# A change to a kernel

A Trainium2 kernel in raw Bass. Each change is traced through the code before it is run; then its result is given, and at the end why.

## The inputs

From the reference program:

~~~python
kernel_name = 'mk_perceiver_d1_seqx_r2_b2b66c'
~~~

The reference program's inputs, by name, type and shape:

~~~text
x: float32 [1, 256, 512]
ctx_1024: float32 [1, 25088, 512]
L0_xattn_Wq: float32 [512, 512]
L0_xattn_Wk: float32 [512, 512]
L0_xattn_Wv: float32 [512, 512]
L0_xattn_Wo: float32 [512, 512]
L0_attn_Wqk: float32 [512, 1024]
L0_attn_bqk: float32 [1024]
L0_attn_Wv: float32 [512, 512]
L0_attn_bv: float32 [512]
L0_attn_Wn: float32 [512, 16]
L0_attn_bn: float32 [16]
L0_attn_Wo: float32 [512, 512]
L0_attn_bo: float32 [512]
L0_ffn_w1_w: float32 [2048, 512]
L0_ffn_w1_s: float32 [2048]
L0_ffn_w2_w: float32 [2048, 512]
L0_ffn_w2_s: float32 [2048]
L0_ffn_h1_w: float32 [2048, 2048]
L0_ffn_h1_s: float32 [2048]
L0_ffn_h2_w: float32 [2048, 2048]
L0_ffn_h2_s: float32 [2048]
L0_ffn_w3_w: float32 [512, 2048]
L0_ffn_w3_s: float32 [512]
~~~

## The kernel

This version passes the check below. Parts that the changes do not touch are left out, as marked.

~~~python
from contextlib import ExitStack
import numpy as np
import concourse.bass as bass
from concourse import mybir
F32 = mybir.dt.float32
F32R = mybir.dt.float32r
BF16 = mybir.dt.bfloat16
ALU = mybir.AluOpType
ACT = mybir.ActivationFunctionType
P = 128
L = 256
E = 512
S = 25088
H = 16
D = E // H
HID = 2048
KE = E // P
KH = HID // P
LT = L // P
HG = P // D
G = H // HG
CH = 512
NC = S // CH
TC = CH // P
EPS = 1e-5
UNIT = KH * P
# ... lines 27 to 51 stand in the diff
        def sb(name, shape, dt=F32):
            return stack.enter_context(nc.sbuf_tensor(name, shape, dt))
        def sem(name):
            return stack.enter_context(nc.semaphore(name))
        wk_hi, wk_lo = sb("wk_hi", [P, KE, E], F32R), sb("wk_lo", [P, KE, E], F32R)
        wv_hi, wv_lo = sb("wv_hi", [P, KE, E], F32R), sb("wv_lo", [P, KE, E], F32R)
        raw = sb("ctx_raw", [P, KE, CH])
        c_hi, c_lo = sb("c_hi", [P, 2, KE, CH], F32R), sb("c_lo", [P, 2, KE, CH], F32R)
        kst = sb("k_stack", [P, 2, HG, G, CH], F32R)
        qst = sb("q_stack", [P, HG, G, L], F32R)
        v = sb("v", [P, 2, E])
        probs = sb("probs", [P, 2, G, HG * L])
        stats, mv = sb("ln_stats", [P, LT, 6]), sb("ln_mv", [P, LT, 4])
        zeros = sb("zeros", [P, 512], BF16)
        piece, piece_hi = sb("piece", [P, 2, PIECE]), sb("piece_hi", [P, PIECE], F32R)
        rest = sb("rest", [P, PIECE])
        exact, zero, unused = keep["exact"], sb("zero", [P, 1]), sb("unused", [P, 1])
        oT, wo_sb = v[:, :, :].rearrange("p a n -> p (a n)").rearrange("p (g l) -> p g l", g=G), raw
        wk_raw = probs[:, 0, 0:2, :].rearrange("p a b -> p (a b)").rearrange("p (k n) -> p k n", k=KE)
        wv_raw = probs[:, 0, 2:4, :].rearrange("p a b -> p (a b)").rearrange("p (k n) -> p k n", k=KE)
        wq_raw = probs[:, 1, 2:4, :].rearrange("p a b -> p (a b)").rearrange("p (k n) -> p k n", k=KE)
        x_sb = probs[:, 1, 0, :].rearrange("p (a n) -> p a n", a=LT)
        xn = probs[:, 1, 1, :].rearrange("p (a n) -> p a n", a=LT)
        xnT = v[:, :, :].rearrange("p a n -> p (a n)").rearrange("p (k l) -> p k l", k=KE)
        sc = [stack.enter_context(nc.psum_tensor(f"sc{i}", [P, HG * L], F32)) for i in range(2)]
        kp = stack.enter_context(nc.psum_tensor("kp", [P, CH], F32))
        vp = stack.enter_context(nc.psum_tensor("vp", [P, E], F32))
        acc = stack.enter_context(nc.psum_tensor("acc", [P, G, L], F32))
        x_loaded, wq_loaded, wo_loaded = sem("x_loaded"), sem("wq_loaded"), sem("wox_loaded")
        wk_loaded, wv_loaded, ctx_loaded = sem("wk_loaded"), sem("wv_loaded"), sem("ctx_loaded")
# ... lines 82 to 92 stand in the diff
        scan_ready, piece_rounded, piece_used = sem("scan_ready"), sem("piece_rounded"), sem("piece_used")
        rest_compared, exact_counted = sem("rest_compared"), sem("exact_counted")
        o_saved, o_projected, x1_ready = sem("o_saved"), sem("o_projected"), sem("x1_ready")
        block = stack.enter_context(nc.Block())
        x_rows = x[0].rearrange("(a p) n -> p a n", p=P)
# ... lines 98 to 104 stand in the diff
            def flags(c):
                return c == 0, c + 1 < NC, c + 2 < NC, c + 3 < NC, False
            one(0, 0, *flags(0))
            with engine.Fori(0, LOOPED // 2) as i:
                one(i * 2 + 1, 1, False, True, True, True, True)
                one(i * 2 + 2, 0, False, True, True, True, True)
            for c in range(LOOPED + 1, NC):
                one(c, c % 2, *flags(c))
# ... lines 113 to 125 stand in the diff
            def one(c, par, first, k_next, split_next, load_next, looped):
                if load_next:
                    sp.wait_ge(ctx_split, c + 3)
                    sp.dma_start(raw[:], ctxT[c + 3]).then_inc(ctx_loaded, 16)
                if looped:
                    for n in range(2, TC + 2):
                        u = c - 1 if n < TC else c % UNITS
                        sp.wait_ge(piece_used, c * TC + (n - 2 - TC + 1))
                        sp.dma_start(piece[:, n % 2, :], w_all[u][:, n % TC * PIECE:(n % TC + 1) * PIECE]
                                     ).then_inc(piece_loaded[n % 2], 16)
            chunks(sp, one)
            sp.wait_ge(ctx_split, NC)
# ... lines 138 to 163 stand in the diff
                    pool.wait_ge(piece_loaded[t % 2], u * (TC // 2 * 16) + (t // 2 + 1) * 16)
                    nc.gpsimd.tensor_tensor(piece_hi[:], piece[:, t % 2, :], zero[:].to_broadcast([P, PIECE]), ALU.add
                                            ).then_inc(piece_rounded, 1)
                    pool.wait_ge(piece_rounded, n + 1)
                    nc.gpsimd.tensor_tensor(rest[:], piece[:, t % 2, :], f32(piece_hi[:]),
                                            ALU.subtract).then_inc(piece_used, 1)
                    pool.wait_ge(piece_used, n + 1)
                    nc.gpsimd.tensor_tensor(unused[:], zero[:], zero[:], ALU.add)
                    nc.gpsimd.tensor_scalar(rest[:], rest[:], 0.0, None, ALU.is_equal).then_inc(rest_compared, 1)
                    pool.wait_ge(rest_compared, n + 1)
                    nc.gpsimd.tensor_tensor(exact[:], exact[:], rest[:], ALU.add).then_inc(exact_counted, 1)
# ... lines 175 to 182 stand in the diff
                    nc.scalar.activation(kst[0:D, par, j, g, :], source[D * j:D * (j + 1), :],
                                         ACT.Copy).then_inc(k_hi, 1)
            def sigmoid(n, tile, t, g, first):
                act.wait_ge(scores_ready, n + 1)
                if not (first and t < 2):
                    act.wait_ge(probs_used, tile - 1)
                nc.scalar.activation(probs[:, t % 2, g, :], sc[g % 2][:], ACT.Sigmoid).then_inc(probs_ready, 1)
            def rounded(hi, source, loaded, count, done):
                act.wait_ge(loaded, count)
                nc.scalar.activation(hi, source, ACT.Copy).then_inc(done, 1)
            rounded(wk_hi[:], wk_raw, wk_loaded, 16, wk_hi_done)
            rounded(c_hi[:, 0, :, :], raw[:], ctx_loaded, 16, ctx_hi)
            rounded(wv_hi[:], wv_raw, wv_loaded, 16, wv_hi_done)
            act.wait_ge(q_made, 1)
            for j in range(HG):
# ... lines 198 to 205 stand in the diff
                    for g in (0, 1):
                        sigmoid(tile * G + g, tile, t, g, first)
                    if k_next:
                        k_rows(tile + TC, 1 - par, t, kp[:])
# ... lines 210 to 220 stand in the diff
                dve.wait_ge(ctx_hi, c + 1)
                nc.vector.tensor_tensor(c_lo[:, par, :, :], raw[:], f32(c_hi[:, par, :, :]),
                                        ALU.subtract).then_inc(ctx_split, 1)
            def k_rest(u, par, g, source):
                for j in range(HG):
# ... lines 226 to 233 stand in the diff
                    dve.wait_ge(probs_used, m - 1)
                nc.vector.tensor_copy(v[:, buf, :], vp[:]).then_inc(v_ready, 1)
            dve.wait_ge(xnT_made, 1)
            nc.vector.tensor_copy(xnT, sc[1][:].rearrange("p (k l) -> p k l", k=KE)).then_inc(xnT_ready, 1)
            dve.wait_ge(wk_hi_done, 1)
            nc.vector.tensor_tensor(wk_lo[:], wk_raw, f32(wk_hi[:]), ALU.subtract).then_inc(wk_split, 1)
            dve.wait_ge(ctx_hi, 1)
            nc.vector.tensor_tensor(c_lo[:, 0, :, :], raw[:], f32(c_hi[:, 0, :, :]), ALU.subtract).then_inc(ctx_split, 1)
            for j in range(HG):
                dve.wait_ge(q_hi, j + 1)
                nc.vector.scalar_tensor_tensor(out=qst[2 * D:3 * D, j, :, :], in0=q_of(j), scalar=SCALE,
                                               in1=f32(qst[0:D, j, :, :]), op0=ALU.mult,
                                               op1=ALU.subtract).then_inc(q_lo, 1)
            for g in range(G):
                k_rest(g, 0, g, k_first[g])
            v_out(0, 0, False)
            def one(c, par, first, k_next, split_next, load_next, looped):
                for t in range(TC):
                    tile = c * TC + t
                    if t == TC - 1 and split_next:
                        dve.wait_ge(v_made, tile + 1)
                        split_chunk(c + 2, par)
                    if k_next:
                        k_rest(tile + TC, 1 - par, t, kp[:])
                    if k_next or t < TC - 1:
                        v_out(tile + 1, (t + 1) % 2, not (first and t == 0))
            chunks(dve, one)
            dve.wait_ge(probs_used, NC * TC)
            for g in range(G):
                nc.vector.tensor_copy(oT[:, g, :], acc[:, g, :]).then_inc(o_saved, 1)
            dve.wait_ge(x_loaded, 32)
            for a, projected in enumerate((kp, vp)):
                dve.wait_ge(o_projected, a + 1)
                nc.vector.tensor_tensor(x1[:, a, :], x1[:, a, :], projected[:], ALU.add).then_inc(x1_ready, 1)
            dve.wait_ge(x1_ready, LT)
# ... lines 269 to 277 stand in the diff
                    last = nc.tensor.transpose(sc[1][:, k * L + a * P:k * L + (a + 1) * P],
                                               xn[:, a, k * P:(k + 1) * P], ident[:])
            last.then_inc(xnT_made, 1)
            pe.wait_ge(wq_loaded, 16)
            pe.wait_ge(xnT_ready, 1)
            for g in range(G):
                for k in range(KE):
                    last = nc.tensor.matmul(sc[0][:, g * L:(g + 1) * L], wq_raw[:, k, g * P:(g + 1) * P],
                                            xnT[:, k, :], start=k == 0, stop=k == KE - 1)
            last.then_inc(q_made, 1)
            def k_project(u, par, g, to, free):
                if free:
                    pe.wait_ge(k_lo, u * HG)
                n = 0
                for w, c in ((wk_hi, c_hi), (wk_lo, c_hi), (wk_hi, c_lo)):
                    for k in range(KE):
                        last = nc.tensor.matmul(to, w[:, k, g * P:(g + 1) * P], c[:, par, k, :],
                                                start=n == 0, stop=n == 3 * KE - 1)
                        n += 1
                last.then_inc(k_made, 1)
            def v_project(m, par, t, free):
                if free:
                    pe.wait_ge(v_ready, m)
                n = 0
                for c, w in ((c_hi, wv_hi), (c_hi, wv_lo), (c_lo, wv_hi)):
                    for k in range(KE):
                        last = nc.tensor.matmul(vp[:], c[:, par, k, t * P:(t + 1) * P], w[:, k, :],
                                                start=n == 0, stop=n == 3 * KE - 1)
                        n += 1
                last.then_inc(v_made, 1)
            def scores(n, par, t, g, free):
                if free:
                    pe.wait_ge(probs_ready, n - 1)
                for j in range(HG):
                    last = nc.tensor.matmul(sc[g % 2][:, j * L:(j + 1) * L],
                                            kst[0:3 * D, par, j, g, t * P:(t + 1) * P],
                                            qst[0:3 * D, j, g, :], start=True, stop=True)
                last.then_inc(scores_ready, 1)
            def weigh(tile, t):
                pe.wait_ge(v_ready, tile + 1)
                for g in range(G):
                    pe.wait_ge(probs_ready, tile * G + g + 1)
                    for j in range(HG):
                        h = g * HG + j
                        last = nc.tensor.matmul(acc[D * j:D * (j + 1), g, :], v[:, t % 2, h * D:(h + 1) * D],
                                                probs[:, t % 2, g, j * L:(j + 1) * L], start=False, stop=False,
                                                skip_group_check=True)
                last.then_inc(probs_used, 1)
            pe.wait_ge(wk_split, 1)
# ... lines 327 to 351 stand in the diff
                        v_project(tile + 1, par if ahead else 1 - par, ahead, True)
                    weigh(tile, t)
            chunks(pe, one)
            pe.wait_ge(wo_loaded, 16)
            for a, to in enumerate((kp, vp)):
                for g in range(G):
                    pe.wait_ge(o_saved, g + 1)
                    last = nc.tensor.matmul(to[:], oT[:, g, a * P:(a + 1) * P], wo_sb[:, g, :],
                                            start=g == 0, stop=g == G - 1)
                last.then_inc(o_projected, 1)
def self_attention(nc, wqk, bqk, wv, bv, wn, bn, wo, bo, w_all, keep):
    ident, x1, x2, xT_psum = keep["ident"], keep["x1"], keep["x2"], keep["xT_psum"]
    raw, raw_loaded, w_hi, w_lo = keep["raw"], keep["raw_loaded"], keep["w_hi"], keep["w_lo"]
    w_rounded, w_split = keep["w_rounded"], keep["w_split"]
    SW = L + P
    with ExitStack() as stack:
        def sb(name, shape, dt=F32):
            return stack.enter_context(nc.sbuf_tensor(name, shape, dt))
        def sem(name):
            return stack.enter_context(nc.semaphore(name))
        wqk_sb, wv_sb, wo_sb = sb("wqk_sb", [P, KE, 2 * E]), sb("wvs_sb", [P, KE, E]), sb("wos_sb", [P, KE, E])
        wn_sb, bqk_sb = sb("wn_sb", [P, KE, H]), sb("bqk_sb", [P, 2 * KE])
        bv_sb, bo_sb, bn_sb, bn_neg = sb("bv_sb", [P, E]), sb("bo_sb", [P, E]), sb("bn_sb", [H, 1]), sb("bn_neg", [H, 1])
        xn, xnT = sb("xn1", [P, LT, E]), sb("xn1T", [P, KE, L])
        qT, kT, v = sb("qT", [P, G, L]), sb("kT", [P, G, L]), sb("vs", [P, LT, E])
        n_inv, heads, n_rows = sb("n_inv", [H, L]), sb("heads", [H, G, P]), sb("n_rows", [P, G, L])
        ones, inexact, differs = sb("ones", [P, 1]), sb("inexact", [P, 1]), sb("differs", [P, PIECE])
        mask, st, cT = sb("mask", [P, SW]), sb("st", [P, H, SW]), sb("cT", [P, G, L])
        stats, mv = sb("ln2_stats", [P, LT, 6]), sb("ln2_mv", [P, LT, 4])
        qk_p = [stack.enter_context(nc.psum_tensor(f"qk_p{i}", [P, 2, L], F32)) for i in range(2)]
        st_p = stack.enter_context(nc.psum_tensor("st_p", [P, HG, 512], F32))
        cx_p = xT_psum[:, :, :].rearrange("p a n -> p (a n)").rearrange("p (g l) -> p g l", g=G)
        v_p, rows_p = st_p[:, 0:LT, :], st_p[:, LT:2 * LT, :].rearrange("p b n -> p (b n)").rearrange("p (g l) -> p g l", g=G)
        n_p = qk_p[1][0:H, 0, :]
        wqk_loaded, wv_loaded, bias_loaded, wo_loaded = (
            sem(n) for n in ("wqk_ld", "wvs_ld", "bias_ld", "wos_ld"))
        mask_one, heads_one, heads_step, const_ready = (
            sem("mask_one"), sem("heads_one"), sem("heads_step"), sem("const2_ready"))
        chain, var_ready, sd_ready, xn_ready = sem("chain2"), sem("var2"), sem("sd2"), sem("xn2_ready")
        xT_made, xT_ready, v_made, v_ready = sem("xT_made"), sem("xT_ready"), sem("vs_made"), sem("vs_ready")
        n_made, bn_ready, n_ready, rows_made, rows_ready = (
            sem("n_made"), sem("bn_ready"), sem("n_ready"), sem("rows_made"), sem("rows_ready"))
        qk_made, q_ready, k_ready = sem("qk_made"), sem("qs_ready"), sem("ks_ready")
        st_made, st_ready, cx_made, cx_ready = sem("st_made"), sem("st_ready"), sem("cx_made"), sem("cx_ready")
        differs_ready, inexact_ready = sem("differs_ready"), sem("inexact_ready")
        ones_ready, inexact_made = sem("ones_ready"), sem("inexact_made")
        x1b_ready, out_made, x2_ready = sem("x1b_ready"), sem("out_made"), sem("x2_ready")
        block = stack.enter_context(nc.Block())
        @block.sync
        def _(sp):
            sp.dma_start(wv_sb[:], wv).then_inc(wv_loaded, 16)
            sp.dma_start(wn_sb[:], wn).then_inc(bias_loaded, 16)
            sp.dma_start(bqk_sb[:], bqk).then_inc(bias_loaded, 16)
            sp.dma_start(bn_sb[:], bn).then_inc(bias_loaded, 16)
            sp.dma_start(bv_sb[:], bv.partition_broadcast(P)).then_inc(bias_loaded, 16)
            sp.dma_start(bo_sb[:], bo.partition_broadcast(P)).then_inc(bias_loaded, 16)
            sp.dma_start(wqk_sb[:], wqk).then_inc(wqk_loaded, 16)
            sp.dma_start(wo_sb[:], wo).then_inc(wo_loaded, 16)
            for q in range(RING):
                sp.dma_start(raw[:, q, :], w_all[q]).then_inc(raw_loaded[q], 16)
        @block.gpsimd
        def _(pool):
            nc.gpsimd.memset(ones[:], 1.0).then_inc(ones_ready, 1)
            nc.gpsimd.memset(heads[:], 1.0).then_inc(heads_one, 1)
            nc.gpsimd.memset(mask[:], 1.0).then_inc(mask_one, 1)
            pool.wait_ge(heads_one, 1)
            nc.gpsimd.affine_select(out=heads[:], in_=heads[:], compare_op=ALU.is_ge, fill=0.0, base=0,
                                    pattern=[[P, G], [1, P]], channel_multiplier=-D).then_inc(heads_step, 1)
            pool.wait_ge(heads_step, 1)
            nc.gpsimd.affine_select(out=heads[:], in_=heads[:], compare_op=ALU.is_ge, fill=0.0, base=D - 1,
                                    pattern=[[-P, G], [-1, P]], channel_multiplier=D).then_inc(const_ready, 1)
            pool.wait_ge(mask_one, 1)
            for at in (0, L):
                nc.gpsimd.affine_select(out=mask[:, at:at + P], in_=mask[:, at:at + P], compare_op=ALU.is_ge,
                                        fill=0.0, base=0, pattern=[[1, P]],
# ... lines 427 to 437 stand in the diff
                nc.scalar.activation(qT[:, g, :], qk_p[g % 2][:, 0, :], ACT.Identity,
                                     bias=bqk_sb[:, g:g + 1]).then_inc(q_ready, 1)
# ... lines 440 to 451 stand in the diff
                dve.wait_ge(xT_made, a + 1)
                nc.vector.tensor_copy(xnT[:, :, a * P:(a + 1) * P],
                                      xT_psum[:, a, :].rearrange("p (k l) -> p k l", k=KE)).then_inc(xT_ready, 1)
            for a in range(LT):
                nc.vector.tensor_tensor(x1[:, a, :], x1[:, a, :], bo_sb[:], ALU.add).then_inc(x1b_ready, 1)
            for a in range(LT):
                dve.wait_ge(v_made, a + 1)
                nc.vector.tensor_tensor(v[:, a, :], v_p[:, a, :], bv_sb[:], ALU.add).then_inc(v_ready, 1)
            def keys(g):
                dve.wait_ge(q_ready, g + 1)
                nc.vector.tensor_scalar_add(kT[:, g, :], qk_p[g % 2][:, 1, :],
                                            bqk_sb[:, KE + g:KE + g + 1]).then_inc(k_ready, 1)
            def masked(g):
                dve.wait_ge(st_made, g + 1)
                nc.vector.tensor_tensor(st[:, g * HG:(g + 1) * HG, :], st_p[:, :, 0:SW],
                                        mask[:].unsqueeze(1).to_broadcast([P, HG, SW]), ALU.mult).then_inc(st_ready, 1)
            def weighed(g):
                dve.wait_ge(cx_made, g + 1)
                nc.vector.tensor_tensor(cT[:, g, :], cx_p[:, g, :], n_rows[:, g, :], ALU.mult).then_inc(cx_ready, 1)
            def w_rest(q):
                dve.wait_ge(w_rounded, q + 1)
                nc.vector.tensor_tensor(w_lo[:, q, :], raw[:, q, :], f32(w_hi[:, q, :]),
                                        ALU.subtract).then_inc(w_split, 1)
# ... lines 475 to 482 left out
            nc.vector.tensor_scalar(differs[:], keep["exact"][:], float(PIECES), None,
# ... lines 484 to 489 left out
            w_rest(0)
            masked(3)
            w_rest(1)
            dve.wait_ge(cx_made, 2)
            weighed(0)
            weighed(1)
            dve.wait_ge(cx_made, G)
            weighed(2)
            weighed(3)
            dve.wait_ge(x1b_ready, LT)
            for a in range(LT):
# ... lines 501 to 510 stand in the diff
                for a in range(LT):
                    pe.wait_ge(xn_ready, done + a + 1)
                    for k in range(KE):
                        last = nc.tensor.transpose(xT_psum[:, a, k * P:(k + 1) * P],
                                                   xn[:, a, k * P:(k + 1) * P], ident[:])
                    last.then_inc(xT_made, 1)
            transposed(0)
            pe.wait_ge(wv_loaded, 16)
            for a in range(LT):
                pe.wait_ge(xT_ready, a + 1)
                for k in range(KE):
                    last = nc.tensor.matmul(v_p[:, a, :], xnT[:, k, a * P:(a + 1) * P], wv_sb[:, k, :],
                                            start=k == 0, stop=k == KE - 1)
                last.then_inc(v_made, 1)
            pe.wait_ge(bias_loaded, 16 * 5)
            for k in range(KE):
                last = nc.tensor.matmul(n_p, wn_sb[:, k, :], xnT[:, k, :], start=k == 0, stop=k == KE - 1)
            last.then_inc(n_made, 1)
            pe.wait_ge(wqk_loaded, 16)
            def queries_keys(g):
# ... lines 531 to 535 left out
                for b in range(2):
                    for k in range(KE):
                        last = nc.tensor.matmul(qk_p[g % 2][:, b, :], wqk_sb[:, k, b * E + g * P:b * E + (g + 1) * P],
                                                xnT[:, k, :], start=k == 0, stop=k == KE - 1)
                last.then_inc(qk_made, 1)
            def scores(g):
# ... lines 542 to 545 left out
                else:
                    pe.wait_ge(v_ready, LT)
                    pe.wait_ge(rows_ready, 1)
                for j in range(HG):
                    rows = slice(D * j, D * (j + 1))
                    nc.tensor.matmul(st_p[:, j, 0:L], kT[rows, g, 0:P], qT[rows, g, :], start=True, stop=True)
                    last = nc.tensor.matmul(st_p[:, j, L:SW], kT[rows, g, P:L], qT[rows, g, P:L],
                                            start=True, stop=True)
                last.then_inc(st_made, 1)
            def weigh(g):
                pe.wait_ge(st_ready, g + 1)
                for s in range(LT):
                    for j in range(HG):
                        h = g * HG + j
                        last = nc.tensor.matmul(cx_p[D * j:D * (j + 1), g, s * P:L], v[:, s, h * D:(h + 1) * D],
                                                st[:, h, s * L:s * L + L - s * P], start=s == 0, stop=s == LT - 1)
# ... lines 562 to 565 left out
            for g in range(G):
# ... lines 567 to 581 left out
            pe.wait_ge(st_ready, G)
            nc.tensor.matmul(st_p[0:1, 0, 0:1], inexact[:], ones[:], start=True, stop=True).then_inc(inexact_made, 1)
            pe.wait_ge(wo_loaded, 16)
            pe.wait_ge(q_ready, G)
            pe.wait_ge(k_ready, G)
            for g in range(G):
                pe.wait_ge(cx_ready, g + 1)
                for a in range(LT):
                    last = nc.tensor.matmul(qk_p[a][:], cT[:, g, a * P:(a + 1) * P], wo_sb[:, g, :],
                                            start=g == 0, stop=g == G - 1)
                    if g == G - 1:
                        last.then_inc(out_made, 1)
            transposed(LT)
# ... lines 595 to 605 left out
def units(engine, one):
# ... lines 607 to 615 left out
def mlp(nc, w_all, scales, s3, out, keep):
    x2, xT_psum, raw, raw_loaded = keep["x2"], keep["xT_psum"], keep["raw"], keep["raw_loaded"]
    w_hi, w_lo, w_rounded, w_split = keep["w_hi"], keep["w_lo"], keep["w_rounded"], keep["w_split"]
    with ExitStack() as stack:
        def sb(name, shape, dt=F32):
            return stack.enter_context(nc.sbuf_tensor(name, shape, dt))
        def sem(name):
            return stack.enter_context(nc.semaphore(name))
# ... lines 624 to 629 left out
        py = [stack.enter_context(nc.psum_tensor(f"py{i}", [P, E], F32)) for i in range(LT)]
        scales_loaded, stored = sem("scales_ld"), sem("stored")
        sums_ready, act_ready, hf_ready = sem("sums_ready"), sem("act_ready"), sem("hf_ready")
        h_rounded, h_ready = sem("h_rounded"), sem("h_ready")
        x_rounded, x_split, y_step, y_ready = sem("x_rounded"), sem("x_split"), sem("y_step"), sem("y_ready")
        y_made = sem("y_made")
        block = stack.enter_context(nc.Block())
        @block.sync
        def _(sp):
            for i, s in enumerate(scales):
                sp.dma_start(scale[:, i, :], s).then_inc(scales_loaded, 16)
            sp.dma_start(s3_sb[:], s3.partition_broadcast(P)).then_inc(scales_loaded, 16)
            def one(layer, i, q):
                if layer == 1 and i == 0:
                    return
                sp.wait_ge(w_split, i * RING + (FIRST[layer] + q - RING + 1))
                sp.dma_start(raw[:, q, :], w_all[i * RING + (FIRST[layer] + q)]).then_inc(raw_loaded[q], 16)
            units(sp, one)
            for a in range(LT):
                sp.wait_ge(y_ready, a + 1)
                sp.dma_start(out[0, a * P:(a + 1) * P, :], y[:, a, :]).then_inc(stored, 16)
            sp.wait_ge(stored, 16 * LT)
        @block.scalar
        def _(act):
            act.wait_ge(scales_loaded, 16 * 5)
            def w_round(layer, i, q):
# ... lines 656 to 662 left out
                nc.scalar.activation(w_hi[:, at, :], raw[:, at, :], ACT.Copy).then_inc(w_rounded, 1)
            def one(layer, i, q):
# ... lines 665 to 681 left out
        def _(dve):
            for a in range(LT):
                cols, made = slice(a * P, (a + 1) * P), xT_psum[:, a, :].rearrange("p (k l) -> p k l", k=KE)
                nc.vector.tensor_copy(h_hi[1][:, 0:KE, cols], made).then_inc(x_rounded, 1)
                dve.wait_ge(x_rounded, a + 1)
                nc.vector.tensor_tensor(h_lo[1][:, 0:KE, cols], made, f32(h_hi[1][:, 0:KE, cols]),
                                        ALU.subtract).then_inc(x_split, 1)
            dve.wait_ge(scales_loaded, 16 * 5)
            def hidden(exact):
                def w_rest(layer, i, q):
# ... lines 692 to 694 left out
                    nc.vector.tensor_tensor(w_lo[:, at, 0:n], raw[:, at, 0:n], f32(w_hi[:, at, 0:n]),
                                            ALU.subtract).then_inc(w_split, 1)
                def h_split(n, o, slot, to):
                    nc.vector.tensor_copy(h_hi[to][:, bass.ds(o, 1), :], hf[:, slot:slot + 1, :]).then_inc(h_rounded, 1)
                    dve.wait_ge(h_rounded, n + 1)
                    nc.vector.tensor_tensor(h_lo[to][:, bass.ds(o, 1), :], hf[:, slot:slot + 1, :],
                                            f32(h_hi[to][:, bass.ds(o, 1), :]), ALU.subtract).then_inc(h_ready, 1)
                def one(layer, i, q):
                    if not (layer == 4 and q + AHEAD >= U3):
                        w_rest(layer, i, q)
                    if layer == 1:
                        for n in (2 * (i * RING + q), 2 * (i * RING + q) + 1):
# ... lines 707 to 709 left out
                            nc.vector.scalar_tensor_tensor(out=hf[:, n % 2, :], in0=ps[n % 4][:, 1, :],
                                                           scalar=scale[:, 1, n:n + 1], in1=gate[:, n % 2, :],
                                                           op0=ALU.mult, op1=ALU.mult).then_inc(hf_ready, 1)
# ... lines 713 to 718 left out
                units(dve, one)
            dve.wait_ge(keep["inexact_ready"], 1)
            count = nc.vector.value_load(keep["any_inexact"][:], min_val=0, max_val=P)
# ... lines 722 to 725 left out
            for a in range(LT):
                dve.wait_ge(y_made, a + 1)
                nc.vector.tensor_tensor(y[:, a, :], py[a][:], s3_sb[:], ALU.mult).then_inc(y_step, 1)
                dve.wait_ge(y_step, a + 1)
                nc.vector.tensor_tensor(y[:, a, :], y[:, a, :], x2[:, a, :], ALU.add).then_inc(y_ready, 1)
        @block.tensor
        def _(pe):
            pe.wait_ge(x_split, LT)
            def multiply(exact):
# ... lines 735 to 737 left out
                def one(layer, i, q):
                    pe.wait_ge(w_split, i * RING + (FIRST[layer] + q + 1))
                    if layer == 1:
                        hi = w_hi[:, q, :].rearrange("p (w o k n) -> p w o k n", w=2, o=2, k=KE)
                        lo = w_lo[:, q, :].rearrange("p (w o k n) -> p w o k n", w=2, o=2, k=KE)
                        for o in range(2):
# ... lines 744 to 746 left out
                            for w in range(2):
                                m = 0
                                for wt, x in terms(hi, lo, h_hi[1], h_lo[1]):
                                    for k in range(KE):
                                        last = nc.tensor.matmul(ps[n % 4][:, w, :], wt[:, w, o, k, :], x[:, k, :],
                                                                start=m == 0, stop=m == passes * KE - 1)
# ... lines 753 to 768 left out
                    else:
# ... lines 770 to 772 left out
                        for a in range(LT):
# ... lines 774 to 780 left out
                                    m += 1
                            if q == U3 - 1:
                                last.then_inc(y_made, 1)
                units(pe, one)
            pe.wait_ge(keep["inexact_ready"], 1)
            count = nc.tensor.value_load(keep["any_inexact"][:], min_val=0, max_val=P)
            with pe.If(count > 0):
                multiply(exact=False)
            with pe.Else():
                multiply(exact=True)
def build(nc, x, ctxT, wqT, wkT, wvT, woT, wqk, bqk, wv, bv, wn, bn, wo, bo,
          w_all, s1, s2, sh1, sh2, s3, out):
# ... lines 793 to 799 stand in the diff
                 "inexact_ready": stack.enter_context(nc.semaphore("any_inexact_ready")),
                 "x2": sb("x2", [P, LT, E]), "raw": sb("w_raw", [P, RING, UNIT]),
                 "w_hi": sb("w_hi", [P, RING, UNIT], F32R), "w_lo": sb("w_lo", [P, RING, UNIT], F32R),
                 "xT_psum": stack.enter_context(nc.psum_tensor("xT_psum", [P, LT, E], F32)),
                 "raw_loaded": [stack.enter_context(nc.semaphore(f"raw_loaded{q}")) for q in range(RING)],
                 "w_rounded": stack.enter_context(nc.semaphore("w_rounded")),
                 "w_split": stack.enter_context(nc.semaphore("w_split"))}
        self_attention(nc, wqk, bqk, wv, bv, wn, bn, wo, bo, w_all, keep)
        mlp(nc, w_all, (s1, s2, sh1, sh2), s3, out, keep)
def kernel(**inputs):
    from concourse import bacc
# ... lines 811 to 816 left out
    w1, w2 = (out_tiles(a[f"L0_ffn_{n}_w"]).reshape(U1, 2, P, KE * P).transpose(0, 2, 1, 3) for n in ("w1", "w2"))
    arrays = {
        "x": a["x"],
        "ctxT": a["ctx_1024"][0].reshape(NC, CH, KE, P).transpose(0, 3, 2, 1),
        "wqT": rows_split(a["L0_xattn_Wq"].T),
# ... lines 822 to 825 left out
        "bqk": a["L0_attn_bqk"].reshape(2 * KE, P).T,
# ... lines 827 to 829 left out
        "w_all": np.concatenate([
# ... lines 831 to 833 left out
            a["L0_ffn_w3_w"].T.reshape(U3, 4, P, E).transpose(0, 2, 1, 3).reshape(U3, P, UNIT)]),
# ... lines 835 to 842 left out
    out = nc.dram_tensor("out_dram", (1, L, E), F32, kind="ExternalOutput").ap()
# ... lines 844 to 846 left out
~~~

## The check

Each version is built for the chip and then run in the instruction-level simulator with its race detector on. The run must end, and the outputs must be finite and agree with the reference within bounds. A version can fail by a data race, a semaphore race, a deadlock, NaN or inf, wrong values, a read of memory that it has not written, or a refusal by the build. The simulator fills memory that was never written with NaN and refuses most reads of bytes that still belong to an earlier tile. The race detector takes semaphore waits and drains, with what follows from them, as order. Queue order serves between TensorE's matmuls and transposes, except in the row-tile case below; on another engine it does not order a compute instruction's write after an earlier compute instruction's read, whatever the distance. It also counts as data races, when nothing orders them, two engines on one PSUM bank and 32-partition quadrant, reads included; two matmuls from different row tiles of one tiling mode into one bank and quadrant; and two Pool instructions in which different Q7 cores both read or both write the same 16 partitions, the cores being counted from each operand's start partition. A wait on an engine's compute instruction covers its earlier compute instructions. Most reads of SBUF or PSUM bytes last written under another tensor's name are refused, padding included.

## Change 1, to the kernel above

~~~diff
--- before.py
+++ after.py
@@ -27,25 +27,40 @@
 assert NC * CH == S and G == TC == KE
 def f32(ap):
     return ap.bitcast(F32)
-def layernorm(nc, dve, x, xn, stats, mv, link, var_ready, sd_ready, times, xn_ready):
-    for a in range(LT):
-        nc.vector.bn_stats(stats[:, a, :], x[:, a, :])
-    link(nc.vector.tensor_copy(mv[:, :, 3:4], x[:, :, 0:1]))
-    for a in range(LT):
-        link(nc.vector.bn_aggr(mv[:, a, 0:2], stats[:, a, :]))
-    nc.vector.tensor_scalar_add(mv[:, :, 2:3], mv[:, :, 1:2], EPS).then_inc(var_ready, 1)
-    dve.wait_ge(sd_ready, times)
-    link(nc.vector.reciprocal(mv[:, :, 3:4], mv[:, :, 2:3]))
-    for a in range(LT):
-        nc.vector.tensor_scalar(xn[:, a, :], x[:, a, :], mv[:, a, 0:1], mv[:, a, 3:4],
-                                ALU.subtract, ALU.mult).then_inc(xn_ready, 1)
 class Chain:
     def __init__(self, engine, sem):
         self.engine, self.sem, self.n = engine, sem, 0
-    def __call__(self, instruction):
+    def add(self, instruction):
         self.n += 1
         instruction.then_inc(self.sem, 1)
-        self.engine.wait_ge(self.sem, self.n)
+        return self.n
+    def wait(self, n):
+        self.engine.wait_ge(self.sem, n)
+def layernorm(nc, dve, x, xn, stats, mv, chain, x_ready, var_ready, sd_ready, done, xn_ready):
+    stat, aggr = [0] * LT, [0] * LT
+    for a in range(LT):
+        if x_ready is not None:
+            dve.wait_ge(x_ready, a + 1)
+        stat[a] = chain.add(nc.vector.bn_stats(stats[:, a, :], x[:, a, :]))
+    for a in range(LT):
+        chain.wait(stat[a])
+        aggr[a] = chain.add(nc.vector.bn_aggr(mv[:, a, 0:2], stats[:, a, :]))
+    for a in range(LT):
+        chain.wait(aggr[a])
+        nc.vector.tensor_scalar_add(mv[:, a, 2:3], mv[:, a, 1:2], EPS).then_inc(var_ready, 1)
+    for a in range(LT):
+        dve.wait_ge(sd_ready, done + a + 1)
+        chain.wait(chain.add(nc.vector.reciprocal(mv[:, a, 3:4], mv[:, a, 2:3])))
+        nc.vector.tensor_scalar(xn[:, a, :], x[:, a, :], mv[:, a, 0:1], mv[:, a, 3:4],
+                                ALU.subtract, ALU.mult).then_inc(xn_ready, 1)
+def roots(nc, act, mv, var_ready, sd_ready, done):
+    for a in range(LT):
+        act.wait_ge(var_ready, done + a + 1)
+        nc.scalar.activation(mv[:, a, 2:3], mv[:, a, 2:3], ACT.Sqrt).then_inc(sd_ready, 1)
+def table(nc, keep, function):
+    one = keep["one"]
+    keep["tables"] += 1
+    nc.scalar.activation(one[:, keep["tables"]:keep["tables"] + 1], one[:, 0:1], function)
 def cross_attention(nc, x, ctxT, wqT, wkT, wvT, woT, w_all, keep):
     ident, x1 = keep["ident"], keep["x1"]
     with ExitStack() as stack:
@@ -82,11 +97,13 @@
         ident_zero, const_ready, chain = sem("ident_zero"), sem("const_ready"), sem("dve_chain")
         var_ready, sd_ready, xn_ready = sem("var_ready"), sem("sd_ready"), sem("xn_ready")
         xnT_made, xnT_ready, q_made = sem("xnT_made"), sem("xnT_ready"), sem("q_made")
+        one_ready = sem("one_ready")
         q_hi, q_lo, q_dup = sem("q_hi"), sem("q_lo"), sem("q_dup")
         wk_hi_done, wv_hi_done = sem("wk_hi_done"), sem("wv_hi_done")
         wk_split, wv_split = sem("wk_split"), sem("wv_split")
         ctx_hi, ctx_split = sem("ctx_hi"), sem("ctx_split")
         k_made, k_hi, k_lo, k_dup = sem("k_made"), sem("k_hi"), sem("k_lo"), sem("k_dup")
+        k_dup0 = sem("k_dup_of_first")
         v_made, v_ready = sem("v_made"), sem("v_ready")
         scores_ready, probs_ready, probs_used = sem("scores_ready"), sem("probs_ready"), sem("probs_used")
         piece_loaded = [sem(f"piece_loaded{i}") for i in range(2)]
@@ -98,7 +115,8 @@
         SCALE = float(D) ** -0.5
         def q_of(j):
             return sc[0][D * j:D * (j + 1), :].rearrange("p (g l) -> p g l", g=G)
-        k_first = (kp[:], vp[:], sc[1][:, 0:CH], sc[1][:, CH:2 * CH])
+        k_first = (kp[:], vp[:], acc[:, 0:2, :].rearrange("p g l -> p (g l)"),
+                   acc[:, 2:4, :].rearrange("p g l -> p (g l)"))
         LOOPED = (NC - 5) // 2 * 2
         assert LOOPED == UNITS and UNIT == TC * PIECE
         def chunks(engine, one):
@@ -113,13 +131,20 @@
         @block.sync
         def _(sp):
             sp.dma_start(x_sb, x_rows).then_inc(x_loaded, 16)
+            sp.dma_start(wq_raw, wqT).then_inc(wq_loaded, 16)
             sp.dma_start(wk_raw, wkT).then_inc(wk_loaded, 16)
-            sp.dma_start(wq_raw, wqT).then_inc(wq_loaded, 16)
             sp.dma_start(raw[:], ctxT[0]).then_inc(ctx_loaded, 16)
             sp.dma_start(wv_raw, wvT).then_inc(wv_loaded, 16)
-            for c in (1, 2):
-                sp.wait_ge(ctx_split, c)
-                sp.dma_start(raw[:], ctxT[c]).then_inc(ctx_loaded, 16)
+            sp.wait_ge(ctx_split, 1)
+            sp.dma_start(raw[:], ctxT[1]).then_inc(ctx_loaded, 16)
+            for j in range(HG):
+                sp.wait_ge(q_hi, j + 1)
+                sp.dma_start(f32(qst[D:2 * D, j, :, :]), f32(qst[0:D, j, :, :])).then_inc(q_dup, 16)
+            for g in range(G):
+                sp.wait_ge(k_hi, (g + 1) * HG)
+                sp.dma_start(f32(kst[2 * D:3 * D, 0, :, g, :]), f32(kst[0:D, 0, :, g, :])).then_inc(k_dup0, 16)
+            sp.wait_ge(ctx_split, 2)
+            sp.dma_start(raw[:], ctxT[2]).then_inc(ctx_loaded, 16)
             sp.dma_start(x1[:], x_rows).then_inc(x_loaded, 16)
             for n in range(2):
                 sp.dma_start(piece[:, n, :], w_all[0][:, n * PIECE:(n + 1) * PIECE]).then_inc(piece_loaded[n], 16)
@@ -138,26 +163,25 @@
             sp.dma_start(wo_sb[:], woT).then_inc(wo_loaded, 16)
         @block.gpsimd
         def _(pool):
+            nc.gpsimd.memset(keep["one"][:, 0:1], 1.0).then_inc(one_ready, 1)
+            nc.gpsimd.memset(zero[:], 0.0).then_inc(one_ready, 1)
             nc.gpsimd.memset(ident[:], 0.0).then_inc(ident_zero, 1)
             nc.gpsimd.memset(zeros[:], 0.0).then_inc(const_ready, 1)
             pool.wait_ge(ident_zero, 1)
             nc.gpsimd.affine_select(out=ident[:], in_=ident[:], compare_op=ALU.not_equal, fill=1.0,
                                     base=0, pattern=[[-1, P]], channel_multiplier=1).then_inc(const_ready, 1)
+            pool.wait_ge(one_ready, 2)
             pool.wait_ge(wv_hi_done, 1)
             nc.gpsimd.tensor_tensor(wv_lo[:], wv_raw, f32(wv_hi[:]), ALU.subtract).then_inc(wv_split, 1)
             pool.wait_ge(wv_split, 1)
-            for j in range(HG):
-                pool.wait_ge(q_hi, j + 1)
-                if j:
-                    pool.wait_ge(q_dup, j)
-                nc.gpsimd.tensor_copy(qst[D:2 * D, j, :, :], qst[0:D, j, :, :]).then_inc(q_dup, 1)
-            pool.wait_ge(q_dup, HG)
+            pool.wait_ge(ctx_loaded, 32)
+            nc.gpsimd.tensor_tensor(c_hi[:, 1, :, :], raw[:], zero[:].unsqueeze(2).to_broadcast([P, KE, CH]),
+                                    ALU.add).then_inc(ctx_hi, 1)
             pool.wait_ge(ctx_hi, 2)
             nc.gpsimd.tensor_tensor(c_lo[:, 1, :, :], raw[:], f32(c_hi[:, 1, :, :]), ALU.subtract).then_inc(ctx_split, 1)
             pool.wait_ge(ctx_split, 2)
             nc.gpsimd.memset(exact[:], 0.0).then_inc(scan_ready, 1)
-            nc.gpsimd.memset(zero[:], 0.0).then_inc(scan_ready, 1)
-            pool.wait_ge(scan_ready, 2)
+            pool.wait_ge(scan_ready, 1)
             with pool.Fori(0, UNITS) as u:
                 for t in range(TC):
                     n = u * TC + t
@@ -175,8 +199,10 @@
                     pool.wait_ge(exact_counted, n + 1)
         @block.scalar
         def _(act):
-            act.wait_ge(var_ready, 1)
-            nc.scalar.activation(mv[:, :, 2:3], mv[:, :, 2:3], ACT.Sqrt).then_inc(sd_ready, 1)
+            act.wait_ge(one_ready, 1)
+            table(nc, keep, ACT.Sqrt)
+            roots(nc, act, mv, var_ready, sd_ready, 0)
+            table(nc, keep, ACT.Sigmoid)
             def k_rows(u, par, g, source):
                 act.wait_ge(k_made, u + 1)
                 for j in range(HG):
@@ -198,8 +224,6 @@
                 nc.scalar.activation(qst[0:D, j, :, :], q_of(j), ACT.Copy, scale=SCALE).then_inc(q_hi, 1)
             for g in range(G):
                 k_rows(g, 0, g, k_first[g])
-                if g == 1:
-                    rounded(c_hi[:, 1, :, :], raw[:], ctx_loaded, 32, ctx_hi)
             def one(c, par, first, k_next, split_next, load_next, looped):
                 for t in range(TC):
                     tile = c * TC + t
@@ -210,11 +234,11 @@
                     for g in (2, 3):
                         sigmoid(tile * G + g, tile, t, g, first)
             chunks(act, one)
+            table(nc, keep, ACT.Sqrt)
         @block.vector
         def _(dve):
-            link = Chain(dve, chain)
             dve.wait_ge(x_loaded, 16)
-            layernorm(nc, dve, x_sb, xn, stats, mv, link, var_ready, sd_ready, 1, xn_ready)
+            layernorm(nc, dve, x_sb, xn, stats, mv, Chain(dve, chain), None, var_ready, sd_ready, 0, xn_ready)
             def split_chunk(c, par):
                 dve.wait_ge(ctx_loaded, 16 * c + 16)
                 nc.vector.tensor_copy(c_hi[:, par, :, :], raw[:]).then_inc(ctx_hi, 1)
@@ -226,8 +250,9 @@
                     dve.wait_ge(k_hi, u * HG + j + 1)
                     nc.vector.tensor_tensor(kst[D:2 * D, par, j, g, :], source[D * j:D * (j + 1), :],
                                             f32(kst[0:D, par, j, g, :]), ALU.subtract).then_inc(k_lo, 1)
-                nc.vector.tensor_copy(kst[2 * D:3 * D, par, :, g, :],
-                                      kst[0:D, par, :, g, :]).then_inc(k_dup, 1)
+                if u is not g:
+                    nc.vector.tensor_copy(kst[2 * D:3 * D, par, :, g, :],
+                                          kst[0:D, par, :, g, :]).then_inc(k_dup, 1)
             def v_out(m, buf, free):
                 dve.wait_ge(v_made, m + 1)
                 if free:
@@ -269,9 +294,6 @@
         @block.tensor
         def _(pe):
             pe.wait_ge(const_ready, 2)
-            for b in range(G * L // 512):
-                nc.tensor.matmul(acc[:, 2 * b:2 * b + 2, :], zeros[:, 0:P], zeros[:], start=True, stop=True,
-                                 skip_group_check=True)
             for a in range(LT):
                 pe.wait_ge(xn_ready, a + 1)
                 for k in range(KE):
@@ -327,25 +349,39 @@
             pe.wait_ge(ctx_split, 1)
             for g in range(G):
                 k_project(g, 0, g, k_first[g], False)
-            pe.wait_ge(wv_split, 1)
-            pe.wait_ge(k_lo, 2 * HG)
-            v_project(0, 0, 0, False)
             pe.wait_ge(q_lo, HG)
-            pe.wait_ge(q_dup, HG)
+            pe.wait_ge(q_dup, HG * 16)
+            def first_stack(g):
+                pe.wait_ge(k_lo, (g + 1) * HG)
+                pe.wait_ge(k_dup0, (g + 1) * 16)
+            def first_tile():
+                pe.wait_ge(wv_split, 1)
+                v_project(0, 0, 0, False)
+                pe.wait_ge(k_lo, G * HG)
+                for b in range(G * L // 512):
+                    nc.tensor.matmul(acc[:, 2 * b:2 * b + 2, :], zeros[:, 0:P], zeros[:], start=True, stop=True,
+                                     skip_group_check=True)
             def one(c, par, first, k_next, split_next, load_next, looped):
-                pe.wait_ge(k_lo, (c + 1) * G * HG)
-                pe.wait_ge(k_dup, (c + 1) * G)
-                if k_next:
-                    pe.wait_ge(ctx_split, c + 2)
+                if not first:
+                    pe.wait_ge(k_lo, (c + 1) * G * HG)
+                    pe.wait_ge(k_dup, c * G)
                 for t in range(TC):
                     tile = c * TC + t
                     for g in (0, 1):
+                        if first and t == 0:
+                            first_stack(g)
                         scores(tile * G + g, par, t, g, not (first and t == 0))
+                    if first and t == 0:
+                        first_tile()
+                    if k_next and t == 0:
+                        pe.wait_ge(ctx_split, c + 2)
                     if k_next:
                         k_project(tile + TC, 1 - par, t, kp[:], True)
                     elif t < TC - 1:
                         v_project(tile + 1, par, t + 1, True)
                     for g in (2, 3):
+                        if first and t == 0:
+                            first_stack(g)
                         scores(tile * G + g, par, t, g, True)
                     if k_next:
                         ahead = t + 1 if t < TC - 1 else 0
@@ -427,11 +463,12 @@
                                         channel_multiplier=-1).then_inc(const_ready, 1)
         @block.scalar
         def _(act):
-            act.wait_ge(var_ready, 1)
-            nc.scalar.activation(mv[:, :, 2:3], mv[:, :, 2:3], ACT.Sqrt).then_inc(sd_ready, 1)
+            roots(nc, act, mv, var_ready, sd_ready, 0)
+            table(nc, keep, ACT.Exp)
             act.wait_ge(bn_ready, 1)
             act.wait_ge(n_made, 1)
             nc.scalar.activation(n_inv[:], n_p, ACT.Exp, bias=bn_neg[:], scale=-1.0).then_inc(n_ready, 1)
+            table(nc, keep, ACT.Sqrt)
             act.wait_ge(bias_loaded, 16 * 5)
             for g in range(G):
                 act.wait_ge(qk_made, g + 1)
@@ -440,12 +477,12 @@
             for q in range(AHEAD):
                 act.wait_ge(raw_loaded[q], 16)
                 nc.scalar.activation(w_hi[:, q, :], raw[:, q, :], ACT.Copy).then_inc(w_rounded, 1)
-            act.wait_ge(var_ready, 2)
-            nc.scalar.activation(mv[:, :, 2:3], mv[:, :, 2:3], ACT.Sqrt).then_inc(sd_ready, 1)
+            roots(nc, act, mv, var_ready, sd_ready, LT)
+            table(nc, keep, ACT.Silu)
         @block.vector
         def _(dve):
-            link = Chain(dve, chain)
-            layernorm(nc, dve, x1, xn, stats, mv, link, var_ready, sd_ready, 1, xn_ready)
+            own = Chain(dve, chain)
+            layernorm(nc, dve, x1, xn, stats, mv, own, None, var_ready, sd_ready, 0, xn_ready)
             dve.wait_ge(bias_loaded, 16 * 5)
             nc.vector.tensor_scalar_mul(bn_neg[:], bn_sb[:], -1.0).then_inc(bn_ready, 1)
             for a in range(LT):
@@ -501,10 +538,9 @@
                 dve.wait_ge(out_made, a + 1)
                 nc.vector.tensor_tensor(x2[:, a, :], qk_p[a][:].rearrange("p b n -> p (b n)"), x1[:, a, :],
                                         ALU.add).then_inc(x2_ready, 1)
+            layernorm(nc, dve, x2, xn, stats, mv, own, x2_ready, var_ready, sd_ready, LT, xn_ready)
             dve.wait_ge(inexact_made, 1)
             nc.vector.tensor_copy(keep["any_inexact"][:], st_p[0:1, 0, 0:1]).then_inc(keep["inexact_ready"], 1)
-            dve.wait_ge(x2_ready, LT)
-            layernorm(nc, dve, x2, xn, stats, mv, link, var_ready, sd_ready, 2, xn_ready)
         @block.tensor
         def _(pe):
             def transposed(done):
@@ -793,7 +829,8 @@
     with ExitStack() as stack:
         def sb(name, shape, dt=F32):
             return stack.enter_context(nc.sbuf_tensor(name, shape, dt))
-        keep = {"ident": sb("ident", [P, P]), "x1": sb("x1", [P, LT, E])}
+        keep = {"ident": sb("ident", [P, P]), "x1": sb("x1", [P, LT, E]),
+                "one": sb("one", [P, 8]), "tables": 0}
         keep["exact"] = sb("exact", [P, PIECE])
         cross_attention(nc, x, ctxT, wqT, wkT, wvT, woT, w_all, keep)
         keep |= {"any_inexact": sb("any_inexact", [1, 1], mybir.dt.int32),
~~~

### Trace

1. Hunks in order.
 - `layernorm` goes per row tile, with `Chain.add`/`wait`. `roots` and `table` are new.
 - New semaphores are `one_ready` and `k_dup0`.
 - `k_first[2]` and `k_first[3]` move from `sc[1]` to the two `acc` banks.
 - SP: the wq load comes earlier, and DMAs now copy the q rows (`q_dup`, +16 each) and the first k rows (`k_dup0`, +16 each).
 - Pool: memsets of `one` and `zero`, q copies removed, rounding of chunk 1 added (`ctx_hi`).
 - ACT: table warmers added, chunk 1 rounding removed.
 - DVE: `k_dup` is skipped for the first chunk.
 - PE: `acc` zeroing moves into `first_tile`, and `first_stack` adds waits per g.
 - Self-attention: `roots`, tables, and the last layernorm before the `any_inexact` copy.
 - Build: `one` is [P, 8].

2. Layernorm. `bn_stats` a increments the chain to 1, 2 and `bn_aggr` waits 1, 2. `tensor_scalar_add` waits `aggr[a]`. ACT waits `var_ready` 1, 2 and DVE waits `sd_ready` 1, 2. The reciprocal is waited before its use as a scalar. For the second use on the same `mv`, `done`=LT gives 3 and 4. Is `mv` overwritten while an old `tensor_scalar` may still read it? That instruction increments `xn_ready`, PE waits for it, and DVE later waits `xT_made`, so the reuse is ordered. `x2_ready` a+1 guards the reads of `x2`. This closes.

3. Tables. The calls are Sqrt, Sigmoid, Sqrt, Exp, Sqrt, Silu: six, in columns 1 to 6 of 8. Column 0 is written by Pool, and ACT waits `one_ready` 1, which the first memset raises. The `zero` memset is second on the same engine, and a wait on it covers the earlier one. Pool waits 2 before using `zero`. Fine.

4. PSUM. `sc` takes 4 banks, `kp` 1, `vp` 1, `acc` 2. Can the zeroing hit live k data? `first_tile` has `pe.wait_ge(k_lo, G * HG)` = 16 first, and each DVE read follows the ACT read through `k_hi`. `v_project(0, ...)` overwrites `vp` (`k_first[1]`): `first_stack(1)` has already waited `k_lo` 8. `scores(0)` overwrites `sc[0]` after `q_lo` 4, and `sc[1]` was drained before `xnT_ready`. At any one time ACT and DVE read different 32-partition quadrants of a k bank. The accumulators are zeroed before the first `weigh`. All of these hold.

5. Aliases in `probs`. `sigmoid` 0 and 1 overwrite `wk_raw`, whose last reader is covered by `wk_split`. `sigmoid` 2 and 3 overwrite `wv_raw`. Pool reads that for `wv_lo`, but scores 2 comes after `pe.wait_ge(wv_split, 1)` in `first_tile`, and ACT waits `scores_ready` 3. Tile 1 lies over x, xn and wq, whose readers ended before `q_made`. Closed by those waits.

6. Chunk 1 on Pool. It waits `ctx_loaded` 32. That DMA waits `ctx_split` 1, which DVE raises after its own `ctx_hi` 1 wait, so Pool's increment cannot meet that wait. `ctx_hi` 2 precedes the subtraction, and chunk 2's load waits `ctx_split` 2. The broadcast of `zero` with an F32R output matches the form of `piece_hi`. No fault.

7. Deadlock? SP issues `ctxT[1]` before it waits on `q_hi` and `k_hi`. `q_hi` needs `q_made`, and `k_hi` needs `k_made`, which needs `wk_split` and `ctx_split` 1. None of them needs SP's later work. `ctx_split` 2 comes from Pool independently. PE waits `ctx_split` 2 only after the first tile's v projection. No cycle.

8. `k_dup` counts. The first chunk adds none because `u is not g` is false there. Chunk 1 adds 4, and `one(1)` waits `c * G` = 4. In the loop `u` is an expression distinct from `g`. The numbers agree.

9. `q_dup`. Four DMAs share one semaphore, and PE waits only `HG * 16` = 64, the total. No partial count is used. Both sides are F32 views, so no cast is asked of an SP DMA.

10. `k_dup0`. SP runs `for g in range(G): sp.wait_ge(k_hi, (g + 1) * HG)` and issues a DMA with `then_inc(k_dup0, 16)`. PE waits `k_dup0` 16, 32, 48, 64 before scores 0, 1, 2, 3. Does anything hold DMA 1 until DMA 0 has landed? SP waits `k_hi` 8, raised by ACT in `k_rows(1, ...)` after `k_made` 2. PE issues all four `k_project` calls before any `first_stack`, and none of them waits `k_dup0`. ACT's `k_rows` does not wait it either. So DMA 0 and DMA 1 (and 2 and 3) can be in flight together.

11. The consequence. As the Trainium skill's DMA page states, when two DMAs in flight share a semaphore, a wait for the first one's full count can pass on early engine completions of the second. Completion is not FIFO per issuing engine. `pe.wait_ge(k_dup0, 16)` can therefore be met by increments of DMA 1 while `kst[2 * D:3 * D, 0, :, 0, :]` is incomplete. Waits 32 and 48 have the same flaw; 64 is a total and is sound.

12. Do other waits bring DMA 0 in before scores 0? `first_stack(0)` adds only `k_lo` 4, from DVE, which never sees the copy. Before it stand `q_lo` and `q_dup` 64, which cover q copies on the same queue but not the k copies issued after them. Nothing closes it.

13. Other semaphores fed by several DMAs, for comparison. `ctx_loaded` loads are serialized by `ctx_split`, `piece_loaded` is split by parity, and `bias_loaded` is awaited at its total of 80. In `x_loaded`, the second DMA follows `ctx_split` 2, after DVE's wait of 16. The partial counts of `k_dup0` stand alone.

14. Weighing. The unordered increments exist on every schedule as an ordering fact, so a detector of ambiguous waits should meet them at the first `k_dup0` wait. A data race on `kst` rows 64 to 95 is the same fault seen through memory and ranks second. The forecast is a semaphore race on `k_dup0`.

Verdict before the run: it fails with a semaphore race (chance of passing: 10 in 100).

### Result

The version failed with a semaphore race.

~~~text
SemaphoreRace: PE (I-1510) waits for semaphore $129 k_dup_of_first >= 16, which can be met by SP (I-68) (incremented it to 16) and also by SP (I-70) (incremented it to 32): on hardware the wait may pass after either.
~~~

## Trying a fix

Step 10 of the trace found this fault. The message's semaphore $129 k_dup_of_first is `k_dup0`; I-68 and I-70 are SP's copies for g = 0 and g = 1, and PE's I-1510 is the first wait. A repair must count each copy alone without holding SP back.

~~~diff
--- before.py
+++ after.py
@@ -104,5 +104,5 @@
         ctx_hi, ctx_split = sem("ctx_hi"), sem("ctx_split")
         k_made, k_hi, k_lo, k_dup = sem("k_made"), sem("k_hi"), sem("k_lo"), sem("k_dup")
-        k_dup0 = sem("k_dup_of_first")
+        k_dup0 = [sem(f"k_dup_of_first{g}") for g in range(G)]
         v_made, v_ready = sem("v_made"), sem("v_ready")
         scores_ready, probs_ready, probs_used = sem("scores_ready"), sem("probs_ready"), sem("probs_used")
@@ -143,5 +143,5 @@
             for g in range(G):
                 sp.wait_ge(k_hi, (g + 1) * HG)
-                sp.dma_start(f32(kst[2 * D:3 * D, 0, :, g, :]), f32(kst[0:D, 0, :, g, :])).then_inc(k_dup0, 16)
+                sp.dma_start(f32(kst[2 * D:3 * D, 0, :, g, :]), f32(kst[0:D, 0, :, g, :])).then_inc(k_dup0[g], 16)
             sp.wait_ge(ctx_split, 2)
             sp.dma_start(raw[:], ctxT[2]).then_inc(ctx_loaded, 16)
@@ -354,5 +354,5 @@
             def first_stack(g):
                 pe.wait_ge(k_lo, (g + 1) * HG)
-                pe.wait_ge(k_dup0, (g + 1) * 16)
+                pe.wait_ge(k_dup0[g], 16)
             def first_tile():
                 pe.wait_ge(wv_split, 1)
~~~

Each of the four semaphores now receives one DMA's 16, so a wait for 16 is a wait for that copy's total, and no other copy can meet it. The cost is three more semaphores, likely within the 256 on the core, of which some are reserved. `q_dup` and the other shared DMA counts are awaited at totals or serialized. The remaining risk is a second fault in this large change that the first one hid, most likely a data race around the moved `k_first` banks. Chance of passing: 83 in 100.

The patched version passed the check.

The run confirms that no fault is left that the check finds; the patched version was not run on a chip. The patch cures the fault and keeps every overlap, at three more semaphores. The cause's "A repair must count each copy alone without holding SP back" is too strict: an SP wait for the earlier copy's full count before the next copy would also order the increments, but would hold SP.

## Why change 1 failed

The rule comes from the Trainium skill's DMA page: DMAs in flight together need a semaphore each where a wait is to show that one of them has landed. A wait for the total of all that were issued, as on `q_dup`, is sound on a shared semaphore. Before the change these rows had no such hazard: DVE filled them with `nc.vector.tensor_copy`, raising `k_dup` by 1 per group, and PE waited for the total, `(c + 1) * G`, before the chunk's scores.

A chip could be harmed too: scores for g = 0 could read rows `2 * D:3 * D` of `kst` before they landed. That harm was not run.

The trace in hindsight. The forecast of the trace was right, and steps 10 to 12 decided it. The message confirms the wait for 16. The flaw named for 32 and 48 follows from the same code, but the run stopped at the first wait. The data race on `kst` that step 14 ranks second is the same fault seen through memory, and the check found none in the patched version. That version keeps `q_dup` awaited at its total of 64, the `acc` banks for the first k projections, Pool's rounding of chunk 1 and the table warmers, so the doubts closed on them in steps 3 to 9 stand closed for this check.

To carry over. When engine copies become several DMAs on one semaphore, check for each wait below the total whether a later DMA can be issued before the earlier one's full count has been awaited. A wait on the source's producer does not show that the earlier DMA has landed.
